# A change to a kernel

A Trainium2 kernel in raw Bass. Each change is traced through the code before it is run; then its result is given, and at the end why.

## The kernel

This version passes the check below. Parts that the changes do not touch are left out, as marked.

~~~python
import math
from contextlib import ExitStack
import numpy as np
import concourse.bass as bass
from concourse import mybir
def macaron_kernel(nc, x, W_in, b_in, conv_w, conv_b, W_xp, b_xp, W_dt, b_dt, A_log, D_skip, W_out, b_out,
                   alpha, beta, Wg, W1, W2, W3, Ws1, Ws2, Ws3, out):
    F32, BF16, U32 = mybir.dt.float32, mybir.dt.bfloat16, mybir.dt.uint32
    ALU, ACT = mybir.AluOpType, mybir.ActivationFunctionType
    BATCH, LEN, C = x.shape
    E, _, H = W1.shape
    HS = Ws1.shape[1]
    DI = W_in.shape[1] // 2
    NS = A_log.shape[1]
    TAPS = conv_w.shape[2]
    P = 128
    NSEQ = 2
    TG = NSEQ * LEN
    TILES = TG // P
    G = BATCH // NSEQ
    HALVES = DI // P
    EH = E * H
    NCHUNK = -(-(EH + HS) // P)
    ECHUNK = EH // P
    LAST = EH + HS - (NCHUNK - 1) * P
    SLOTS = 2 * NS
    DI_TG = HALVES * TG
    PAD = TAPS - 1
    LN_EPS, STD_EPS = 1e-5, 1e-6
    PARTS = 3
    KP = 32 * PARTS
    ORDER = list(range(ECHUNK, NCHUNK)) + list(range(ECHUNK))
    def rows(j):
        return LAST if j == NCHUNK - 1 else P
    PLAN = {
        1: ["gate_y"], 2: ["outproj"], 3: ["x1n", "outT"], 4: ["resid_ln"], 5: ["ln_scale"], 6: ["ln_out"],
        7: ["stats1"], 8: ["norm1"], 9: ["xT1"], 10: ["logits1"], 11: ["route1"], 12: ["weights1"], 13: ["wT1"],
        14: ["stats0"], 15: ["norm0"], 16: ["yT0"], 17: ["addy0", "xT0"], 18: ["stats2", "logits0"],
        19: ["norm2", "route0"], 20: ["xT2", "weights0"], 21: ["in0"], 22: ["in1"], 23: ["conv0", "in2"],
        24: ["conv1", "in3"], 25: ["dt0"], 26: ["dt1"], 27: ["xproj"], 28: ["bcparts", "wT0"],
        29: ["delta", "bcT"], 31: ["yT1", "addy1"],
    }
    UP0, UP1 = 0, 15
    MISC_ENTRY = ["xT0", "logits0", "wT0"]
    MISC_LEAD = ["yT0", "xT2", "in0", "in1", "in2", "in3", "dt0", "dt1", "xproj", "bcT"]
    MISC_TAIL = ["outproj", "outT", "xT1", "logits1", "wT1", "yT1"]
    def enters(k):
        return not isinstance(k, int) or 0 <= k + 2 < G
    def lead(k):
        return not isinstance(k, int) or 0 <= k + 1 < G
    def scans(k):
        return not isinstance(k, int) or 0 <= k < G
    def tail(k):
        return not isinstance(k, int) or k >= 1
    def misc_list(k):
        names = (enters(k) * MISC_ENTRY) + (lead(k) * MISC_LEAD) + (tail(k) * MISC_TAIL)
        return [n for s in range(SLOTS) for n in PLAN.get(s, []) if n in names]
    def before(k, names_of):
        if isinstance(k, int):
            return sum(len(names_of(i)) for i in range(-2, k))
        return sum(len(names_of(i)) for i in range(-2, 1)) + (k - 1) * len(names_of(1))
    def turn(k, name):
        return before(k, misc_list) + misc_list(k).index(name) + 1
    def turn_last(k, name):
        after = misc_list(k - 1 if isinstance(k, int) else 0)
        return before(k, misc_list) - (len(after) - 1 - after.index(name))
    def ffn_no(k, f):
        if isinstance(k, int) and k < 1:
            return k + 1
        if isinstance(k, int) and k >= G - 1:
            return 2 * (G - 1) + (k - (G - 1))
        return 2 * k + f
    def route_no(k, step):
        return ffn_no(k, 1) if step.endswith("1") else ffn_no(k + 1, 0)
    def fcount(k, f, per, n):
        return ffn_no(k, f) * per + n
    def f_parity(k, f):
        return ffn_no(k, f) % 2 if isinstance(k, int) else f
    def up_unit(k, slot):
        if UP0 <= slot < UP0 + NCHUNK and lead(k):
            return 0, slot - UP0
        if UP1 <= slot < UP1 + NCHUNK and tail(k):
            return 1, slot - UP1
        return None
    def gate_unit(k, slot):
        return up_unit(k, slot - 1) if slot else None
    def back_unit(k, slot):
        return up_unit(k, slot - 2) if slot > 1 else None
    def iterations(engine, body):
        body(-2, 0)
        body(-1, 1)
        body(0, 0)
        with engine.Fori(1, G - 3, 2) as k:
            body(k, 1)
            body(k + 1, 0)
        for k in range(G - 3, G + 1):
            body(k, k % 2)
    ctx = ExitStack()
    with ctx:
        def sb(name, shape, dt=F32):
            return ctx.enter_context(nc.sbuf_tensor(name, shape, dt))
        def pb(name, shape=(P, TG)):
            return ctx.enter_context(nc.psum_tensor(name, list(shape), F32))
        def sem(name):
            return ctx.enter_context(nc.semaphore(name))
        XS = 4
        xres = sb("xres", [P, XS, TILES, C])
# ... lines 108 to 115 left out
        conv_w_c = sb("conv_w_c", [P, HALVES, TAPS])
        conv_b_c = sb("conv_b_c", [P, HALVES])
        b_dt_c = sb("b_dt_c", [P, HALVES])
# ... lines 119 to 124 left out
        alpha_b = sb("alpha_b", [P, C])
        beta_b = sb("beta_b", [P, C])
# ... lines 127 to 129 left out
        sel_w = sb("sel_w", [KP, ECHUNK, P], BF16)
# ... lines 131 to 136 left out
        mv = [sb(f"mv{f}", [P, TILES, 2]) for f in range(2)]
        mv1 = sb("mvx", [P, 2, TILES, 2])
        rstd1 = sb("rstdx", [P, 2, TILES])
        mvr = sb("mvr", [P, TILES, 2])
        varp = sb("varp", [P, 4, TILES])
        rstd = [sb(f"rstd{f}", [P, TILES]) for f in range(2)]
        stdr = sb("stdr", [P, 3, TILES])
# ... lines 144 to 159 left out
        wT = [sb(f"wT{f}", [KP, TG], BF16) for f in range(2)]
        NSILU = 4
# ... lines 162 to 165 left out
        xin = sb("xin", [P, HALVES, NSEQ, PAD + LEN])
        conv = sb("conv", [P, HALVES, NSEQ, LEN])
        xconv = [sb(f"xconv{i}", [P, HALVES, TG]) for i in range(2)]
        zs = [sb(f"zs{i}", [P, HALVES, TG]) for i in range(2)]
        dpre = sb("dpre", [P, HALVES, TG])
        dtmp = sb("dtmp", [P, HALVES, TG])
        delta = [sb(f"delta{i}", [P, HALVES, TG]) for i in range(2)]
# ... lines 173 to 176 left out
        bcparts = sb("bcparts", [P, TILES, KP], BF16)
        bcT = [sb(f"bcT{i}", [KP, TG], BF16) for i in range(2)]
        NA, NC = 4, 4
# ... lines 180 to 187 left out
        rtok = sb("rtok", [P, TILES, C])
        ps_h1 = [pb("ps_h1a"), pb("ps_h1b")]
        ps_h2 = [pb("ps_h2a"), pb("ps_h2b")]
        ps_wb, ps_y, ps_bc, ps_m = (pb(n) for n in ("ps_wb", "ps_y", "ps_bc", "ps_m"))
# ... lines 192 to 199 left out
        misc_taken = sem("misc_taken")
# ... lines 201 to 206 left out
        h1_full, h2_full, wb_full = sem("h1_full"), sem("h2_full"), sem("wb_full")
        silu_done, mid_done, gate_done, down_done = sem("silu_done"), sem("mid_done"), sem("gate_done"), sem("down_done")
        y_taken = sem("y_taken")
        xin_ready, conv_ready, xconv_ready = sem("xin_ready"), sem("conv_ready"), sem("xconv_ready")
        zs_ready, logterm_ready, softplus_chain = sem("zs_ready"), sem("logterm_ready"), sem("softplus_chain")
        delta_ready, du_ready, bcparts_ready = sem("delta_ready"), sem("du_ready"), sem("bcparts_ready")
        decay_ready, b_full, c_full, crow_ready = sem("decay_ready"), sem("b_full"), sem("c_full"), sem("crow_ready")
        dbx_done, scan_done, prod_done, acc_done = sem("dbx_done"), sem("scan_done"), sem("prod_done"), sem("acc_done")
        yg_ready = sem("yg_ready")
        x_added = sem("x_added")
        dve_stats, dve_route, dve_conv, dve_bc, dve_fin = (sem(n) for n in (
            "dve_stats", "dve_route", "dve_conv", "dve_bc", "dve_fin"))
        class Chain:
            def __init__(self, engine, sem, per, number):
                self.engine, self.sem, self.per, self.at, self.n = engine, sem, per, number * per, 0
            def link(self, ins):
                self.n += 1
                ins.then_inc(self.sem, 1)
                self.engine.wait_ge(self.sem, self.at + self.n)
            def end(self):
                assert self.n == self.per, (self.n, self.per)
        N_CONSTS, N_MADE = 22, 19
        ROUTE_LINKS, FIN_LINKS = 13, 7
        block = ctx.enter_context(nc.Block())
        @block.sync
        def _(sp):
            def load(g, slot):
                sp.dma_start(xres[:, slot, :, :],
                             x[bass.ds(g * NSEQ, NSEQ)].rearrange("b (t p) c -> p (b t) c", p=P)).then_inc(x_loaded, 16)
            def store(g, slot, k):
                sp.wait_ge(misc_taken, turn(k, "yT1"))
                sp.wait_ge(x_loaded, 16 * min(g + XS, G) if isinstance(k, int) else 16 * (g + XS))
                sp.dma_start(out[bass.ds(g * NSEQ, NSEQ)].rearrange("b (t p) c -> p (b t) c", p=P),
                             xres[:, slot, :, :]).then_inc(x_stored, 16)
                sp.wait_ge(x_stored, 16 * (g + 1))
            for g in range(XS):
                load(g, g)
                sp.wait_ge(x_loaded, 16 * (g + 1))
            with sp.Fori(1, G - XS + 1) as k:
                store(k - 1, (k - 1) % XS, k)
                load(k - 1 + XS, (k - 1) % XS)
            for k in range(G - XS + 1, G + 1):
                store(k - 1, (k - 1) % XS, k)
        @block.gpsimd
        def _(pool):
            made = 0
            def made_one(ins):
                nonlocal made
                made += 1
                ins.then_inc(consts_made, 1)
                pool.wait_ge(consts_made, made)
# ... lines 258 to 280 left out
            def power(dst, src, exponent, ready, done, value):
                pool.wait_ge(ready, value)
                nc.gpsimd.tensor_tensor(dst, src, exponent, ALU.pow).then_inc(done, 1)
            def body(k, odd):
                for slot in range(SLOTS):
                    for step in PLAN.get(slot, []):
                        if step == "stats0" and enters(k):
                            power(rstd[0][:], varp[:, 0, :], pow_mhalf[:], var_ready[0], rstd_ready[0], k + 3)
                        elif step == "stats1" and tail(k):
                            power(rstd[1][:], varp[:, 1, :], pow_mhalf[:], var_ready[1], rstd_ready[1], k)
                        elif step == "stats2" and lead(k):
                            power(rstd1[:, 1 - odd, :], varp[:, 2, :], pow_mhalf[:], var_ready[2],
                                  rstd_ready[2], k + 2)
                        elif step == "resid_ln" and tail(k):
                            power(stdr[:, 0, :], varp[:, 3, :], pow_half[:], var_ready[3], rstd_ready[3], k)
                        elif (step == "route0" and enters(k)) or (step == "route1" and tail(k)):
                            n = route_no(k, step) + 1
                            pool.wait_ge(drop_ready, n)
                            nc.gpsimd.tensor_tensor(edrop[:], euler[:], drop[:], ALU.pow).then_inc(edrop_ready, 1)
                    if scans(k) and slot % 2 == 0:
                        s = slot // 2
                        c_all = crow[:, s % NC, :].unsqueeze(1).to_broadcast([P, HALVES, TG])
                        pool.wait_ge(scan_done, NS * k + s + 1)
                        pool.wait_ge(crow_ready, NS * k + s + 1)
                        if s == 0:
                            nc.gpsimd.tensor_tensor(yacc[odd][:], hist[:, s % 2, :, :], c_all, ALU.mult
                                                    ).then_inc(prod_done, 1)
                        else:
                            if s > 2 or not isinstance(k, int) or k > 0:
                                pool.wait_ge(acc_done, (NS - 1) * k + s - 2 + (s == 1))
                            nc.gpsimd.tensor_tensor(prod[:, s % 2, :, :], hist[:, s % 2, :, :], c_all, ALU.mult
                                                    ).then_inc(prod_done, 1)
                        if s > 1:
                            accumulate(k, odd, s - 1)
                        if s == NS - 1:
                            accumulate(k, odd, s)
            def accumulate(k, odd, s):
                pool.wait_ge(prod_done, NS * k + s + 1)
                if s > 1:
                    pool.wait_ge(acc_done, (NS - 1) * k + s - 1)
                nc.gpsimd.tensor_tensor(yacc[odd][:], yacc[odd][:], prod[:, s % 2, :, :], ALU.add
                                        ).then_inc(acc_done, 1)
            iterations(pool, body)
        @block.scalar
        def _(act):
            n_const = 0
            def const(dst, src):
                nonlocal n_const
                n_const += 1
                act.dma_start(dst, src).then_inc(consts_loaded, 16)
# ... lines 331 to 358 left out
            def take(k, name):
                act.wait_ge(misc_full, turn(k, name))
            def decays(g, par, states):
                for s in states:
                    if s >= NA or not isinstance(g, int) or g > 0:
                        act.wait_ge(scan_done, NS * g + s - NA + 1)
                    if s == 0:
                        act.wait_ge(delta_ready, g + 1)
                    for half in range(HALVES):
                        d = delta[par][:, half, :].rearrange("p (b t) -> p b t", b=NSEQ)
                        ins = nc.scalar.activation(decay[:, s % NA, half, :, 1:LEN], d[:, :, 1:LEN], ACT.Exp,
                                                   scale=a_neg[:, half, s:s + 1])
                    ins.then_inc(decay_ready, 1)
            def copy_c(g, s):
                act.wait_ge(c_full, NS * g + s + 1)
                if s >= NC or not isinstance(g, int) or g > 0:
                    act.wait_ge(prod_done, NS * g + s - NC + 1)
                nc.scalar.activation(crow[:, s % NC, :], ps_bc[:], ACT.Copy).then_inc(crow_ready, 1)
            def body(k, odd):
                nxt = 1 - odd
                for slot in range(SLOTS):
                    if slot == SLOTS - 2 and lead(k):
                        copy_c(k + 1, 0)
                    elif slot % 2 == 0 and scans(k) and slot < SLOTS - 2:
                        copy_c(k, slot // 2 + 1)
                    u = up_unit(k, slot)
                    if u is not None:
                        f, pos = u
                        r = rows(ORDER[pos])
# ... lines 388 to 394 left out
                    for step in PLAN.get(slot, []):
# ... lines 396 to 420 left out
                        elif step in ("in2", "in3") and lead(k):
                            half = int(step[2]) - HALVES
                            take(k, step)
                            nc.scalar.activation(zs[nxt][:, half, :], ps_m[:], ACT.Silu,
                                                 bias=b_in_c[:, HALVES + half:HALVES + half + 1]
                                                 ).then_inc(misc_taken, 1)
                        elif step in ("conv0", "conv1") and lead(k):
                            half = int(step[4])
                            act.wait_ge(conv_ready, HALVES * (k + 1) + half + 1)
                            nc.scalar.activation(xconv[nxt][:, half, :],
                                                 conv[:, half, :, :].rearrange("p b t -> p (b t)"), ACT.Silu,
                                                 bias=conv_b_c[:, half:half + 1]).then_inc(xconv_ready, 1)
                        elif step in ("dt0", "dt1") and lead(k):
                            half = int(step[2])
                            take(k, step)
                            nc.scalar.activation(dpre[:, half, :], ps_m[:], ACT.Identity,
                                                 bias=b_dt_c[:, half:half + 1]).then_inc(misc_taken, 1)
                            if half == HALVES - 1:
                                act.wait_ge(misc_taken, turn(k, "dt1"))
                                chain = Chain(act, softplus_chain, 2, k + 1)
                                chain.link(nc.scalar.activation(dtmp[:], dpre[:], ACT.Abs))
                                chain.link(nc.scalar.activation(dtmp[:], dtmp[:], ACT.Exp, scale=-1.0))
                                chain.end()
                                nc.scalar.activation(dtmp[:], dtmp[:], ACT.Ln, bias=1.0).then_inc(logterm_ready, 1)
                    if slot == SLOTS - 1 and lead(k):
                        decays(k + 1, nxt, range(NA // 2))
                    elif slot % 4 == 0 and slot + 4 < SLOTS and scans(k):
                        decays(k, odd, range(slot // 2 + 2, slot // 2 + 4))
            iterations(act, body)
        @block.vector
        def _(dve):
# ... lines 452 to 460 left out
            dve.wait_ge(pads_zero, 5)
            def plain_wait():
                dve.wait_ge(pads_zero, 5)
            def statistics(src, which, agg, signal_n, number, scale, shift):
                chain = Chain(dve, dve_stats, 2, number)
                for t in range(TILES):
                    ins = nc.vector.bn_stats(bnst[:, which, t, :], src[:, t, :])
                chain.link(ins)
                nc.vector.memset(carrier[:], 0.0)
                for t in range(TILES):
                    ins = nc.vector.bn_aggr(agg[:, t, :], bnst[:, which, t, :])
                chain.link(ins)
                chain.end()
                nc.vector.tensor_scalar(varp[:, which, :], agg[:, :, 1], scale, shift, ALU.mult, ALU.add
                                        ).then_inc(var_ready[which], 1)
            STATS = {"stats0": 0, "stats1": 1, "stats2": 2, "resid_ln": 3}
            def stats_list(k):
                there = {"stats0": enters(k), "stats1": tail(k), "stats2": lead(k), "resid_ln": tail(k)}
                return [STATS[n] for s in range(SLOTS) for n in PLAN.get(s, []) if there.get(n)]
            def stats_no(k, which):
                return before(k, stats_list) + stats_list(k).index(which)
            def normalise(dst, src, agg, inv):
                for t in range(TILES):
                    ins = nc.vector.tensor_scalar(dst[:, t, :], src[:, t, :], agg[:, t, 0:1], inv[:, t:t + 1],
                                                  ALU.subtract, ALU.mult)
                return ins
            def split(chain, whole, rem, rem2, parts, width):
                hi, md, lo = (parts[:, :, 32 * q:32 * q + width] for q in range(PARTS))
                chain.link(nc.vector.tensor_copy(hi, whole))
                chain.link(nc.vector.tensor_tensor(rem, whole, hi, ALU.subtract))
                chain.link(nc.vector.tensor_copy(md, rem))
                chain.link(nc.vector.tensor_tensor(rem2, rem, md, ALU.subtract))
                return nc.vector.tensor_copy(lo, rem2)
            route_chain = fin_chain = None
            def input_term(g, par, s):
                dve.wait_ge(b_full, NS * g + s + 1)
                if s == 0:
                    dve.wait_ge(du_ready, g + 1)
                nc.vector.tensor_tensor(dbx[:, s % 2, :, :], du[par][:],
                                        ps_bc[:].unsqueeze(1).to_broadcast([P, HALVES, TG]), ALU.mult
                                        ).then_inc(dbx_done, 1)
            def body(k, odd):
                nonlocal route_chain, fin_chain
                nxt = 1 - odd
                entering, ahead, behind = (k + 2) % XS, (k + 1) % XS, (k - 1) % XS if tail(k) else 0
                for slot in range(SLOTS):
# ... lines 507 to 545 left out
                    for step in PLAN.get(slot, []):
                        if step == "stats0" and enters(k):
                            plain_wait()
                            dve.wait_ge(x_loaded, 16 * (k + 3))
                            statistics(xres[:, entering, :, :], 0, mv[0], 0, stats_no(k, 0), 1.0, LN_EPS)
                        elif step == "stats1" and tail(k):
                            plain_wait()
                            dve.wait_ge(x_added, k)
                            statistics(xres[:, behind, :, :], 1, mv[1], 1, stats_no(k, 1), 1.0, LN_EPS)
                        elif step == "stats2" and lead(k):
                            plain_wait()
                            dve.wait_ge(misc_taken, turn(k, "yT0"))
                            statistics(xres[:, ahead, :, :], 2, mv1[:, nxt, :, :], 2, stats_no(k, 2), 1.0, LN_EPS)
                        elif step == "norm0" and enters(k):
                            dve.wait_ge(rstd_ready[0], k + 3)
                            normalise(xn[0], xres[:, entering, :, :], mv[0], rstd[0]).then_inc(norm_ready[0], 1)
# ... lines 562 to 606 left out
                        elif step == "addy0" and lead(k) or step == "addy1" and tail(k):
                            f = int(step[4])
                            dve.wait_ge(misc_full, turn(k, f"yT{f}"))
                            xr = xres[:, behind if f else ahead, :, :].rearrange("p t c -> p (t c)")
                            nc.vector.scalar_tensor_tensor(xr, ps_m[:], 0.5, xr, ALU.mult, ALU.add
                                                           ).then_inc(misc_taken, 1)
                        elif step in ("conv0", "conv1") and lead(k):
                            half = int(step[4])
                            acc = conv[:, half, :, :]
                            dve.wait_ge(misc_taken, turn(k, f"in{half}"))
                            chain = Chain(dve, dve_conv, TAPS - 1, HALVES * (k + 1) + half)
                            ins = nc.vector.tensor_scalar(acc, xin[:, half, :, 0:LEN], conv_w_c[:, half, 0:1], None,
                                                          ALU.mult)
                            for tap in range(1, TAPS):
                                chain.link(ins)
                                ins = nc.vector.scalar_tensor_tensor(acc, xin[:, half, :, tap:tap + LEN],
                                                                     conv_w_c[:, half, tap:tap + 1], acc,
                                                                     ALU.mult, ALU.add)
                            chain.end()
                            ins.then_inc(conv_ready, 1)
                        elif step == "delta" and lead(k):
                            dve.wait_ge(logterm_ready, k + 2)
                            nc.vector.scalar_tensor_tensor(delta[nxt][:], dpre[:], 0.0, dtmp[:], ALU.max, ALU.add
# ... lines 630 to 651 left out
                            nc.vector.tensor_tensor(yg[:], yg[:], zs[nxt][:], ALU.mult).then_inc(yg_ready, 1)
                            fin_chain = chain
                        elif step == "x1n" and tail(k):
                            normalise(rtok, xres[:, behind, :, :], mv1[:, nxt, :, :], rstd1[:, nxt, :]
                                      ).then_inc(dve_fin, 1)
                            fin_chain.n += 1
                            dve.wait_ge(dve_fin, fin_chain.at + fin_chain.n)
                        elif step == "resid_ln" and tail(k):
                            dve.wait_ge(misc_full, turn(k, "outT"))
                            r2 = rtok[:].rearrange("p t c -> p (t c)")
                            nc.vector.tensor_tensor(r2, r2, ps_m[:], ALU.add).then_inc(misc_taken, 1)
                            plain_wait()
                            dve.wait_ge(misc_taken, turn(k, "outT"))
                            statistics(rtok, 3, mvr, 3, stats_no(k, 3), C / (C - 1), 0.0)
                        elif step == "ln_scale" and tail(k):
                            chain = fin_chain
                            dve.wait_ge(rstd_ready[3], k)
                            chain.link(nc.vector.tensor_scalar(stdr[:, 1, :], stdr[:, 0, :], STD_EPS, None, ALU.add))
                            chain.link(nc.vector.reciprocal(stdr[:, 2, :], stdr[:, 1, :]))
                            chain.link(normalise(rtok, rtok, mvr, stdr[:, 2, :]))
                            chain.link(nc.vector.tensor_tensor(rtok[:], rtok[:],
                                                               alpha_b[:].unsqueeze(1).to_broadcast([P, TILES, C]),
                                                               ALU.mult))
                            chain.link(nc.vector.tensor_tensor(rtok[:], rtok[:],
                                                               beta_b[:].unsqueeze(1).to_broadcast([P, TILES, C]),
                                                               ALU.add))
                            chain.end()
                        elif step == "ln_out" and tail(k):
                            nc.vector.tensor_tensor(xres[:, behind, :, :], xres[:, behind, :, :], rtok[:], ALU.add
                                                    ).then_inc(x_added, 1)
            iterations(dve, body)
        @block.tensor
        def _(pe):
            pe.wait_ge(consts_loaded, 16 * N_CONSTS)
            pe.wait_ge(consts_made, N_MADE)
            def claim(k, name):
                n = turn(k, name) - 1
                if not isinstance(n, int) or n > 0:
                    pe.wait_ge(misc_taken, n)
            def to_rows(src, width, idn, dst):
                for t in range(TILES):
                    ins = nc.tensor.transpose(dst[0:width, t * P:(t + 1) * P], src[:, t, :] if len(src.shape) == 3
                                              else src[:, t * P:(t + 1) * P], idn[:])
                return ins
            def row_c(g, par, s):
                if s or not isinstance(g, int) or g > 0:
                    pe.wait_ge(dbx_done, NS * g + s)
                nc.tensor.matmul(ps_bc[:], sel_bc[:, NS + s, :], bcT[par][:], start=True, stop=True
                                 ).then_inc(c_full, 1)
            def row_b(g, par, s):
                pe.wait_ge(crow_ready, NS * g + s + 1)
                nc.tensor.matmul(ps_bc[:], sel_bc[:, s, :], bcT[par][:], start=True, stop=True).then_inc(b_full, 1)
            def body(k, odd):
                nxt = 1 - odd
                for slot in range(SLOTS):
                    if slot == SLOTS - 2 and lead(k):
                        pe.wait_ge(misc_taken, turn(k, "bcT"))
                        row_c(k + 1, nxt, 0)
                    elif slot == SLOTS - 1 and lead(k):
                        row_b(k + 1, nxt, 0)
                    elif scans(k) and slot < SLOTS - 2:
                        (row_b if slot % 2 else row_c)(k, odd, slot // 2 + 1)
                    g = gate_unit(k, slot)
                    if g is not None and ORDER[g[1]] < ECHUNK:
                        f, pos = g
                        if ORDER[pos] == 0:
                            pe.wait_ge(misc_taken, turn(k, "wT1") if f else turn_last(k, "wT0"))
                        pe.wait_ge(gate_done, fcount(k, f, NCHUNK, pos))
                        nc.tensor.matmul(ps_wb[:], sel_w[:, ORDER[pos], :], wT[f][:], start=True, stop=True
                                         ).then_inc(wb_full, 1)
                    u = up_unit(k, slot)
                    if u is not None:
                        f, pos = u
# ... lines 725 to 730 left out
                            pe.wait_ge(silu_done, n - 1)
                        nc.tensor.matmul(ps_h1[pos % 2][0:r, :], up_w[:, 0, j * P:j * P + r], xnT[f][:],
                                         start=True, stop=True).then_inc(h1_full, 1)
                    d = back_unit(k, slot)
                    if d is not None:
                        fd, posd = d
                        jd = ORDER[posd]
# ... lines 738 to 740 left out
                            pe.wait_ge(y_taken, ffn_no(k, fd))
                        nc.tensor.matmul(ps_y[:], down_w[0:rd, jd, :], gated[0:rd, (posd + NCHUNK * f_parity(k, fd)) % NSILU, :], start=(posd == 0),
                                         stop=(posd == NCHUNK - 1)).then_inc(down_done, 1)
                    if u is not None:
                        if not isinstance(n, int) or n >= 2:
                            pe.wait_ge(gate_done, n - 1)
                        nc.tensor.matmul(ps_h2[pos % 2][0:r, :], up_w[:, 1, j * P:j * P + r], xnT[f][:],
                                         start=True, stop=True).then_inc(h2_full, 1)
                    for step in PLAN.get(slot, []):
# ... lines 750 to 786 left out
                                                       stop=(half == HALVES - 1))
                            ins.then_inc(misc_full, 1)
                        elif step == "xproj" and lead(k):
                            claim(k, step)
                            for t in range(TILES):
                                for half in range(HALVES):
                                    ins = nc.tensor.matmul(ps_m[:, t * 2 * NS:(t + 1) * 2 * NS],
# ... lines 794 to 807 left out
_INS = ["x", "W_in", "b_in", "conv_w", "conv_b", "W_xp", "b_xp", "W_dt", "b_dt", "A_log", "D_skip", "W_out", "b_out",
        "alpha", "beta"]
_FFN = ["Wg", "W1", "W2", "W3", "Ws1", "Ws2", "Ws3"]
def kernel(**inputs):
# ... lines 812 to 815 left out
    for name in [f"L0_attn_{n}" for n in _INS] + [f"L0_ffn_{n}" for n in _FFN]:
        a = np.ascontiguousarray(inputs[name])
        arrays[name] = a
        args.append(nc.dram_tensor(name, a.shape, mybir.dt.from_np(a.dtype), kind="ExternalInput").ap())
    shape = arrays["L0_attn_x"].shape
    out = nc.dram_tensor("out", shape, mybir.dt.float32, kind="ExternalOutput").ap()
# ... lines 822 to 825 left out
~~~

## The check

Each version is built for the chip and then run in the instruction-level simulator with its race detector on. The run must end, and the outputs must be finite and agree with the reference within bounds. A version can fail by a data race, a semaphore race, a deadlock, NaN or inf, wrong values, a read of memory that it has not written, or a refusal by the build. The simulator fills memory that was never written with NaN and refuses most reads of bytes that still belong to an earlier tile. The race detector takes semaphore waits and drains, with what follows from them, as order. Queue order serves between TensorE's matmuls and transposes, except in the row-tile case below; on another engine it does not order a compute instruction's write after an earlier compute instruction's read, whatever the distance. It also counts as data races, when nothing orders them, two engines on one PSUM bank and 32-partition quadrant, reads included; two matmuls from different row tiles of one tiling mode into one bank and quadrant; and two Pool instructions in which different Q7 cores both read or both write the same 16 partitions, the cores being counted from each operand's start partition. A wait on an engine's compute instruction covers its earlier compute instructions. Most reads of SBUF or PSUM bytes last written under another tensor's name are refused, padding included.

## Change 1, to the kernel above

~~~diff
--- before.py
+++ after.py
@@ -33,14 +33,15 @@
     def rows(j):
         return LAST if j == NCHUNK - 1 else P
     PLAN = {
-        1: ["gate_y"], 2: ["outproj"], 3: ["x1n", "outT"], 4: ["resid_ln"], 5: ["ln_scale"], 6: ["ln_out"],
-        7: ["stats1"], 8: ["norm1"], 9: ["xT1"], 10: ["logits1"], 11: ["route1"], 12: ["weights1"], 13: ["wT1"],
-        14: ["stats0"], 15: ["norm0"], 16: ["yT0"], 17: ["addy0", "xT0"], 18: ["stats2", "logits0"],
-        19: ["norm2", "route0"], 20: ["xT2", "weights0"], 21: ["in0"], 22: ["in1"], 23: ["conv0", "in2"],
-        24: ["conv1", "in3"], 25: ["dt0"], 26: ["dt1"], 27: ["xproj"], 28: ["bcparts", "wT0"],
-        29: ["delta", "bcT"], 31: ["yT1", "addy1"],
+        1: ["gate_y"], 2: ["outproj"], 3: ["x1n", "outT"], 4: ["resid"], 5: ["stats3"], 6: ["stats0"],
+        7: ["ln_norm"], 8: ["norm0"], 11: ["stats1"], 12: ["norm1"], 13: ["xT1"], 14: ["xT0", "logits1"],
+        15: ["route1"], 16: ["yT0", "addy0"], 17: ["stats2", "weights1"], 18: ["norm2", "wT1", "logits0"],
+        19: ["route0", "xT2"], 20: ["in0"], 21: ["in1", "conv0a"], 22: ["in2", "conv0b", "conv1a"],
+        23: ["in3", "conv1b"], 24: ["dt0", "weights0"], 25: ["dt1"], 26: ["xproj", "bcparts"],
+        28: ["delta", "bcT"], 29: ["wT0"], 31: ["yT1", "addy1"],
     }
     UP0, UP1 = 0, 15
+    DECAYS = {0: 2, 4: 4, 8: 6, 12: 8, 16: 10, 20: 12, 22: 14}
     MISC_ENTRY = ["xT0", "logits0", "wT0"]
     MISC_LEAD = ["yT0", "xT2", "in0", "in1", "in2", "in3", "dt0", "dt1", "xproj", "bcT"]
     MISC_TAIL = ["outproj", "outT", "xT1", "logits1", "wT1", "yT1"]
@@ -213,7 +214,8 @@
         decay_ready, b_full, c_full, crow_ready = sem("decay_ready"), sem("b_full"), sem("c_full"), sem("crow_ready")
         dbx_done, scan_done, prod_done, acc_done = sem("dbx_done"), sem("scan_done"), sem("prod_done"), sem("acc_done")
         yg_ready = sem("yg_ready")
-        x_added = sem("x_added")
+        ln_ready, ln_scaled, ln_shifted = sem("ln_ready"), sem("ln_scaled"), sem("ln_shifted")
+        mamba_added = sem("mamba_added")
         dve_stats, dve_route, dve_conv, dve_bc, dve_fin = (sem(n) for n in (
             "dve_stats", "dve_route", "dve_conv", "dve_bc", "dve_fin"))
         class Chain:
@@ -226,7 +228,7 @@
             def end(self):
                 assert self.n == self.per, (self.n, self.per)
         N_CONSTS, N_MADE = 22, 19
-        ROUTE_LINKS, FIN_LINKS = 13, 7
+        ROUTE_LINKS, FIN_LINKS = 13, 4
         block = ctx.enter_context(nc.Block())
         @block.sync
         def _(sp):
@@ -282,6 +284,8 @@
                 pool.wait_ge(ready, value)
                 nc.gpsimd.tensor_tensor(dst, src, exponent, ALU.pow).then_inc(done, 1)
             def body(k, odd):
+                nxt = 1 - odd
+                behind = (k - 1) % XS if tail(k) else 0
                 for slot in range(SLOTS):
                     for step in PLAN.get(slot, []):
                         if step == "stats0" and enters(k):
@@ -291,12 +295,22 @@
                         elif step == "stats2" and lead(k):
                             power(rstd1[:, 1 - odd, :], varp[:, 2, :], pow_mhalf[:], var_ready[2],
                                   rstd_ready[2], k + 2)
-                        elif step == "resid_ln" and tail(k):
+                        elif step == "stats3" and tail(k):
                             power(stdr[:, 0, :], varp[:, 3, :], pow_half[:], var_ready[3], rstd_ready[3], k)
                         elif (step == "route0" and enters(k)) or (step == "route1" and tail(k)):
                             n = route_no(k, step) + 1
                             pool.wait_ge(drop_ready, n)
                             nc.gpsimd.tensor_tensor(edrop[:], euler[:], drop[:], ALU.pow).then_inc(edrop_ready, 1)
+                        elif step == "ln_norm" and tail(k):
+                            pool.wait_ge(ln_ready, k)
+                            nc.gpsimd.tensor_tensor(rtok[:], rtok[:], alpha_b[:].unsqueeze(1).to_broadcast(
+                                [P, TILES, C]), ALU.mult).then_inc(ln_scaled, 1)
+                            pool.wait_ge(ln_scaled, k)
+                            nc.gpsimd.tensor_tensor(rtok[:], rtok[:], beta_b[:].unsqueeze(1).to_broadcast(
+                                [P, TILES, C]), ALU.add).then_inc(ln_shifted, 1)
+                            pool.wait_ge(ln_shifted, k)
+                            nc.gpsimd.tensor_tensor(xres[:, behind, :, :], xres[:, behind, :, :], rtok[:], ALU.add
+                                                    ).then_inc(mamba_added, 1)
                     if scans(k) and slot % 2 == 0:
                         s = slot // 2
                         c_all = crow[:, s % NC, :].unsqueeze(1).to_broadcast([P, HALVES, TG])
@@ -381,6 +395,9 @@
                         copy_c(k + 1, 0)
                     elif slot % 2 == 0 and scans(k) and slot < SLOTS - 2:
                         copy_c(k, slot // 2 + 1)
+                    if "dt1" in PLAN.get(slot - 1, []) and lead(k):
+                        act.wait_ge(softplus_chain, (HALVES + 1) * (k + 2))
+                        nc.scalar.activation(dtmp[:], dtmp[:], ACT.Ln, bias=1.0).then_inc(logterm_ready, 1)
                     u = up_unit(k, slot)
                     if u is not None:
                         f, pos = u
@@ -424,7 +441,7 @@
                             nc.scalar.activation(zs[nxt][:, half, :], ps_m[:], ACT.Silu,
                                                  bias=b_in_c[:, HALVES + half:HALVES + half + 1]
                                                  ).then_inc(misc_taken, 1)
-                        elif step in ("conv0", "conv1") and lead(k):
+                        elif step in ("conv0b", "conv1b") and lead(k):
                             half = int(step[4])
                             act.wait_ge(conv_ready, HALVES * (k + 1) + half + 1)
                             nc.scalar.activation(xconv[nxt][:, half, :],
@@ -433,19 +450,18 @@
                         elif step in ("dt0", "dt1") and lead(k):
                             half = int(step[2])
                             take(k, step)
+                            nc.scalar.activation(dtmp[:, half, :], ps_m[:], ACT.Abs,
+                                                 bias=b_dt_c[:, half:half + 1]).then_inc(softplus_chain, 1)
                             nc.scalar.activation(dpre[:, half, :], ps_m[:], ACT.Identity,
                                                  bias=b_dt_c[:, half:half + 1]).then_inc(misc_taken, 1)
                             if half == HALVES - 1:
-                                act.wait_ge(misc_taken, turn(k, "dt1"))
-                                chain = Chain(act, softplus_chain, 2, k + 1)
-                                chain.link(nc.scalar.activation(dtmp[:], dpre[:], ACT.Abs))
-                                chain.link(nc.scalar.activation(dtmp[:], dtmp[:], ACT.Exp, scale=-1.0))
-                                chain.end()
-                                nc.scalar.activation(dtmp[:], dtmp[:], ACT.Ln, bias=1.0).then_inc(logterm_ready, 1)
+                                act.wait_ge(softplus_chain, (HALVES + 1) * (k + 2) - 1)
+                                nc.scalar.activation(dtmp[:], dtmp[:], ACT.Exp, scale=-1.0
+                                                     ).then_inc(softplus_chain, 1)
                     if slot == SLOTS - 1 and lead(k):
                         decays(k + 1, nxt, range(NA // 2))
-                    elif slot % 4 == 0 and slot + 4 < SLOTS and scans(k):
-                        decays(k, odd, range(slot // 2 + 2, slot // 2 + 4))
+                    elif slot in DECAYS and scans(k):
+                        decays(k, odd, range(DECAYS[slot], DECAYS[slot] + 2))
             iterations(act, body)
         @block.vector
         def _(dve):
@@ -461,7 +477,7 @@
             dve.wait_ge(pads_zero, 5)
             def plain_wait():
                 dve.wait_ge(pads_zero, 5)
-            def statistics(src, which, agg, signal_n, number, scale, shift):
+            def statistics(src, which, agg, number, scale, shift):
                 chain = Chain(dve, dve_stats, 2, number)
                 for t in range(TILES):
                     ins = nc.vector.bn_stats(bnst[:, which, t, :], src[:, t, :])
@@ -473,9 +489,9 @@
                 chain.end()
                 nc.vector.tensor_scalar(varp[:, which, :], agg[:, :, 1], scale, shift, ALU.mult, ALU.add
                                         ).then_inc(var_ready[which], 1)
-            STATS = {"stats0": 0, "stats1": 1, "stats2": 2, "resid_ln": 3}
+            STATS = {"stats0": 0, "stats1": 1, "stats2": 2, "stats3": 3}
             def stats_list(k):
-                there = {"stats0": enters(k), "stats1": tail(k), "stats2": lead(k), "resid_ln": tail(k)}
+                there = {"stats0": enters(k), "stats1": tail(k), "stats2": lead(k), "stats3": tail(k)}
                 return [STATS[n] for s in range(SLOTS) for n in PLAN.get(s, []) if there.get(n)]
             def stats_no(k, which):
                 return before(k, stats_list) + stats_list(k).index(which)
@@ -491,7 +507,7 @@
                 chain.link(nc.vector.tensor_copy(md, rem))
                 chain.link(nc.vector.tensor_tensor(rem2, rem, md, ALU.subtract))
                 return nc.vector.tensor_copy(lo, rem2)
-            route_chain = fin_chain = None
+            route_chain = fin_chain = conv_chain = conv_last = None
             def input_term(g, par, s):
                 dve.wait_ge(b_full, NS * g + s + 1)
                 if s == 0:
@@ -500,7 +516,7 @@
                                         ps_bc[:].unsqueeze(1).to_broadcast([P, HALVES, TG]), ALU.mult
                                         ).then_inc(dbx_done, 1)
             def body(k, odd):
-                nonlocal route_chain, fin_chain
+                nonlocal route_chain, fin_chain, conv_chain, conv_last
                 nxt = 1 - odd
                 entering, ahead, behind = (k + 2) % XS, (k + 1) % XS, (k - 1) % XS if tail(k) else 0
                 for slot in range(SLOTS):
@@ -547,15 +563,15 @@
                         if step == "stats0" and enters(k):
                             plain_wait()
                             dve.wait_ge(x_loaded, 16 * (k + 3))
-                            statistics(xres[:, entering, :, :], 0, mv[0], 0, stats_no(k, 0), 1.0, LN_EPS)
+                            statistics(xres[:, entering, :, :], 0, mv[0], stats_no(k, 0), 1.0, LN_EPS)
                         elif step == "stats1" and tail(k):
                             plain_wait()
-                            dve.wait_ge(x_added, k)
-                            statistics(xres[:, behind, :, :], 1, mv[1], 1, stats_no(k, 1), 1.0, LN_EPS)
+                            dve.wait_ge(mamba_added, k)
+                            statistics(xres[:, behind, :, :], 1, mv[1], stats_no(k, 1), 1.0, LN_EPS)
                         elif step == "stats2" and lead(k):
                             plain_wait()
                             dve.wait_ge(misc_taken, turn(k, "yT0"))
-                            statistics(xres[:, ahead, :, :], 2, mv1[:, nxt, :, :], 2, stats_no(k, 2), 1.0, LN_EPS)
+                            statistics(xres[:, ahead, :, :], 2, mv1[:, nxt, :, :], stats_no(k, 2), 1.0, LN_EPS)
                         elif step == "norm0" and enters(k):
                             dve.wait_ge(rstd_ready[0], k + 3)
                             normalise(xn[0], xres[:, entering, :, :], mv[0], rstd[0]).then_inc(norm_ready[0], 1)
@@ -610,20 +626,25 @@
                             xr = xres[:, behind if f else ahead, :, :].rearrange("p t c -> p (t c)")
                             nc.vector.scalar_tensor_tensor(xr, ps_m[:], 0.5, xr, ALU.mult, ALU.add
                                                            ).then_inc(misc_taken, 1)
-                        elif step in ("conv0", "conv1") and lead(k):
+                        elif step in ("conv0a", "conv1a") and lead(k):
                             half = int(step[4])
                             acc = conv[:, half, :, :]
                             dve.wait_ge(misc_taken, turn(k, f"in{half}"))
-                            chain = Chain(dve, dve_conv, TAPS - 1, HALVES * (k + 1) + half)
-                            ins = nc.vector.tensor_scalar(acc, xin[:, half, :, 0:LEN], conv_w_c[:, half, 0:1], None,
-                                                          ALU.mult)
-                            for tap in range(1, TAPS):
-                                chain.link(ins)
-                                ins = nc.vector.scalar_tensor_tensor(acc, xin[:, half, :, tap:tap + LEN],
-                                                                     conv_w_c[:, half, tap:tap + 1], acc,
-                                                                     ALU.mult, ALU.add)
-                            chain.end()
-                            ins.then_inc(conv_ready, 1)
+                            conv_chain = Chain(dve, dve_conv, TAPS - 1, HALVES * (k + 1) + half)
+                            conv_chain.link(nc.vector.tensor_scalar(acc, xin[:, half, :, 0:LEN],
+                                                                    conv_w_c[:, half, 0:1], None, ALU.mult))
+                            conv_last = nc.vector.scalar_tensor_tensor(acc, xin[:, half, :, 1:1 + LEN],
+                                                                       conv_w_c[:, half, 1:2], acc, ALU.mult, ALU.add)
+                        elif step in ("conv0b", "conv1b") and lead(k):
+                            half = int(step[4])
+                            acc = conv[:, half, :, :]
+                            for tap in range(2, TAPS):
+                                conv_chain.link(conv_last)
+                                conv_last = nc.vector.scalar_tensor_tensor(acc, xin[:, half, :, tap:tap + LEN],
+                                                                           conv_w_c[:, half, tap:tap + 1], acc,
+                                                                           ALU.mult, ALU.add)
+                            conv_chain.end()
+                            conv_last.then_inc(conv_ready, 1)
                         elif step == "delta" and lead(k):
                             dve.wait_ge(logterm_ready, k + 2)
                             nc.vector.scalar_tensor_tensor(delta[nxt][:], dpre[:], 0.0, dtmp[:], ALU.max, ALU.add
@@ -652,33 +673,23 @@
                             nc.vector.tensor_tensor(yg[:], yg[:], zs[nxt][:], ALU.mult).then_inc(yg_ready, 1)
                             fin_chain = chain
                         elif step == "x1n" and tail(k):
-                            normalise(rtok, xres[:, behind, :, :], mv1[:, nxt, :, :], rstd1[:, nxt, :]
-                                      ).then_inc(dve_fin, 1)
-                            fin_chain.n += 1
-                            dve.wait_ge(dve_fin, fin_chain.at + fin_chain.n)
-                        elif step == "resid_ln" and tail(k):
+                            fin_chain.link(normalise(rtok, xres[:, behind, :, :], mv1[:, nxt, :, :],
+                                                     rstd1[:, nxt, :]))
+                        elif step == "resid" and tail(k):
                             dve.wait_ge(misc_full, turn(k, "outT"))
                             r2 = rtok[:].rearrange("p t c -> p (t c)")
                             nc.vector.tensor_tensor(r2, r2, ps_m[:], ALU.add).then_inc(misc_taken, 1)
+                        elif step == "stats3" and tail(k):
                             plain_wait()
                             dve.wait_ge(misc_taken, turn(k, "outT"))
-                            statistics(rtok, 3, mvr, 3, stats_no(k, 3), C / (C - 1), 0.0)
-                        elif step == "ln_scale" and tail(k):
+                            statistics(rtok, 3, mvr, stats_no(k, 3), C / (C - 1), 0.0)
+                        elif step == "ln_norm" and tail(k):
                             chain = fin_chain
                             dve.wait_ge(rstd_ready[3], k)
                             chain.link(nc.vector.tensor_scalar(stdr[:, 1, :], stdr[:, 0, :], STD_EPS, None, ALU.add))
                             chain.link(nc.vector.reciprocal(stdr[:, 2, :], stdr[:, 1, :]))
-                            chain.link(normalise(rtok, rtok, mvr, stdr[:, 2, :]))
-                            chain.link(nc.vector.tensor_tensor(rtok[:], rtok[:],
-                                                               alpha_b[:].unsqueeze(1).to_broadcast([P, TILES, C]),
-                                                               ALU.mult))
-                            chain.link(nc.vector.tensor_tensor(rtok[:], rtok[:],
-                                                               beta_b[:].unsqueeze(1).to_broadcast([P, TILES, C]),
-                                                               ALU.add))
                             chain.end()
-                        elif step == "ln_out" and tail(k):
-                            nc.vector.tensor_tensor(xres[:, behind, :, :], xres[:, behind, :, :], rtok[:], ALU.add
-                                                    ).then_inc(x_added, 1)
+                            normalise(rtok, rtok, mvr, stdr[:, 2, :]).then_inc(ln_ready, 1)
             iterations(dve, body)
         @block.tensor
         def _(pe):
@@ -704,21 +715,6 @@
             def body(k, odd):
                 nxt = 1 - odd
                 for slot in range(SLOTS):
-                    if slot == SLOTS - 2 and lead(k):
-                        pe.wait_ge(misc_taken, turn(k, "bcT"))
-                        row_c(k + 1, nxt, 0)
-                    elif slot == SLOTS - 1 and lead(k):
-                        row_b(k + 1, nxt, 0)
-                    elif scans(k) and slot < SLOTS - 2:
-                        (row_b if slot % 2 else row_c)(k, odd, slot // 2 + 1)
-                    g = gate_unit(k, slot)
-                    if g is not None and ORDER[g[1]] < ECHUNK:
-                        f, pos = g
-                        if ORDER[pos] == 0:
-                            pe.wait_ge(misc_taken, turn(k, "wT1") if f else turn_last(k, "wT0"))
-                        pe.wait_ge(gate_done, fcount(k, f, NCHUNK, pos))
-                        nc.tensor.matmul(ps_wb[:], sel_w[:, ORDER[pos], :], wT[f][:], start=True, stop=True
-                                         ).then_inc(wb_full, 1)
                     u = up_unit(k, slot)
                     if u is not None:
                         f, pos = u
@@ -731,6 +727,13 @@
                             pe.wait_ge(silu_done, n - 1)
                         nc.tensor.matmul(ps_h1[pos % 2][0:r, :], up_w[:, 0, j * P:j * P + r], xnT[f][:],
                                          start=True, stop=True).then_inc(h1_full, 1)
+                    if slot == SLOTS - 2 and lead(k):
+                        pe.wait_ge(misc_taken, turn(k, "bcT"))
+                        row_c(k + 1, nxt, 0)
+                    elif slot == SLOTS - 1 and lead(k):
+                        row_b(k + 1, nxt, 0)
+                    elif scans(k) and slot < SLOTS - 2:
+                        (row_b if slot % 2 else row_c)(k, odd, slot // 2 + 1)
                     d = back_unit(k, slot)
                     if d is not None:
                         fd, posd = d
@@ -741,6 +744,14 @@
                             pe.wait_ge(y_taken, ffn_no(k, fd))
                         nc.tensor.matmul(ps_y[:], down_w[0:rd, jd, :], gated[0:rd, (posd + NCHUNK * f_parity(k, fd)) % NSILU, :], start=(posd == 0),
                                          stop=(posd == NCHUNK - 1)).then_inc(down_done, 1)
+                    g = gate_unit(k, slot)
+                    if g is not None and ORDER[g[1]] < ECHUNK:
+                        f, pos = g
+                        if ORDER[pos] == 0:
+                            pe.wait_ge(misc_taken, turn(k, "wT1") if f else turn_last(k, "wT0"))
+                        pe.wait_ge(gate_done, fcount(k, f, NCHUNK, pos))
+                        nc.tensor.matmul(ps_wb[:], sel_w[:, ORDER[pos], :], wT[f][:], start=True, stop=True
+                                         ).then_inc(wb_full, 1)
                     if u is not None:
                         if not isinstance(n, int) or n >= 2:
                             pe.wait_ge(gate_done, n - 1)
@@ -787,6 +798,7 @@
                                                        stop=(half == HALVES - 1))
                             ins.then_inc(misc_full, 1)
                         elif step == "xproj" and lead(k):
+                            pe.wait_ge(xconv_ready, HALVES * (k + 2))
                             claim(k, step)
                             for t in range(TILES):
                                 for half in range(HALVES):
~~~

### Trace

1. Hunks in order:
- PLAN is rescheduled and DECAYS added. This alters every `turn` on `misc_full`/`misc_taken` (bank ps_m) and `stats_no`.
- Semaphores: x_added goes; ln_ready, ln_scaled, ln_shifted, mamba_added arrive. FIN_LINKS goes from 7 to 4.
- Pool: `behind`, and three tensor_tensor on rtok, alpha_b, beta_b, xres.
- ACT: Ln moves to the slot after dt1, Abs reads ps_m per half, softplus_chain has three counts per group, decays follow DECAYS.
- DVE: `statistics` loses an argument, each conv is split in two steps, the layer norm is shortened.
- PE: h1 now precedes row_c/row_b; the gate block (ps_wb) moves between the down matmul and the h2 matmul; xproj waits on xconv_ready.

2. PLAN order. In a full middle trip the misc list becomes outproj, outT, xT1, xT0, logits1, yT0, wT1, logits0, xT2, in0..in3, dt0, dt1, xproj, bcT, wT0, yT1. The `for step in PLAN.get(slot, [])` loops run in this same order, and `claim` waits for turn−1. At k=-2 only xT0, logits0, wT0 exist, so `turn_last(-1,"wT0")` = 3−0 = 3. For a symbolic k, misc_list(0) ends with wT0, so the wait is for all of the previous body's turns, yT1 included. That is stricter, but yT1 is taken by `addy1` in the earlier body, so it can be met.

3. wT1 at slot 18: does a gate ask for it sooner? The first expert gate is at slot 16 + (NCHUNK − ECHUNK), before the slot's PLAN steps. With one or two shared chunks it would wait before the transpose is issued. The sizes come from inputs that are not printed, so this stays undecided.

4. Layer norm on Pool. DVE normalise raises ln_ready; Pool waits `ln_ready, k`, then ln_scaled, then ln_shifted, each count one per tail body from k=1. stats1 waits `mamba_added, k`, which also orders the next x1n write of rtok and the later writes of mvr and stdr. The operands are all SBUF, legal for Pool. alpha_b reaches Pool through the DVE's wait on ln_ready if the DVE waits for constants in its left-out prologue; the DVE read alpha_b before, after those lines. Links: gate_y had 7−6=1; now 1+1+2=4, which agrees.

5. Pool cycle? Pool slot 5 does stats3, slot 6 stats0 and then product 3, slot 7 waits ln_ready. DVE ln_norm needs `rstd_ready[3], k`, raised at Pool slot 5. No loop is formed there.

6. Softplus counts. At k=-1: Abs gives 1 and 2, Exp waits 3·1−1=2 and gives 3, Ln waits 3. At k=0: 4, 5, 6. The next group's Abs rewrites dtmp after `act.wait_ge(delta_ready, g + 1)` in decays at slot 31, so the delta read is over. misc_taken sits on the Identity after Abs, and a wait on it covers Abs.

7. Conv. With TAPS=4, say, conv0a links one, conv0b links two: 3 = TAPS−1. conv0b finishes before conv1a rebinds `conv_chain`, both in slot 22's order. ACT reads after `conv_ready`. Closed.

8. DECAYS at slot 22: states 14, 15 wait scan_done up to 16g+12, scan 11. ACT has already issued copy_c(12), its silu and the in2 step by then. The scan lines are left out; nothing printed shows the DVE needing a later ACT instruction.

9. PE order: h1 ahead of row_c waits `silu_done, n - 1`, a unit two back. The gate wait is `fcount(k, f, NCHUNK, pos)`, earlier units only. Waits alone look sound, but which names does the moved block bind?
- The u block: `f, pos = u`, then h1 goes to `ps_h1[pos % 2]`.
- Later, the moved block: `f, pos = g`.
- Then h2: `nc.tensor.matmul(ps_h2[pos % 2][0:r, :], up_w[:, 1, j * P:j * P + r], xnT[f][:]`.
Before the change `f, pos = u` came after `f, pos = g` and restored both. Now nothing rebinds them; the down block uses `fd, posd`.

10. Run it at k=-1, the first body with units (lead is true, f=0). Let S = NCHUNK − ECHUNK, the count of leading shared chunks. Slots 0..S: the gate unit is None or shared, `ORDER[g[1]] < ECHUNK` is false, and pos stays right. Slot S+1: u=(0,S+1), g=(0,S), ORDER[S]=0, so pos becomes S. The h2 of unit S+1 goes to `ps_h2[S % 2]`, the bank holding unit S, instead of the other. j and r keep unit S+1's values. This repeats for all later expert units, in every body and for f=1 in tail bodies. If NCHUNK is 15, f is also wrong at slot 15.

11. Is that write ordered after the DVE's reading of unit S? The h2 wait is `pe.wait_ge(gate_done, n - 1)`; with n = S+1 for this first FFN it asks for S gates, units 0..S−1. That suits the bank of unit n−2, not of unit n−1. The moved gate waits gate_done ≥ S, the same. wb_full for unit S is raised only just before, on PE itself, and its gate consumes it afterwards. The down matmul of the slot is unit S−1; its wait is in left-out lines, but needs unit S−1 only. So the printed waits leave unit S's consumer of ps_h2[S % 2] unordered against PE's overwrite. The PSUM page of the Trainium skill says the hardware neither arbitrates nor stalls when two engines use one bank and quadrant, and reports a collision.

12. Other results of the same fault: the consumer of unit S+1 would read the stale bank (S+1)%2, giving wrong finite values. The bank has been written by an earlier unit (unit 0 or a later shared one where S≥1), so NaN is not what comes first. The exact consumer lines (DVE 507–545) are left out, yet h2_full, mid_done and gate_done show another engine reading ps_h2 by unit parity.

13. Weighing: the rebinding of `pos` is certain and met in body −1, ahead of the possible wT1 stall of step 3, which belongs to tail bodies from k=1. The forecast is a data race on a ps_h2 bank, PE writing unit S+1 while unit S is still being read; wrong values would be the second face of it if the hidden lines happened to order the read.

Verdict before the run: it fails with a data race (chance of passing: 4 in 100).

### Result

The version failed with a data race.

~~~text
PsumBankConflict: PSUM bank conflict (core 0): DVE READ(ps_h2b) and the earlier PE WRITE(ps_h2b) both use PSUM bank 3, partitions 0-31, and nothing orders them: the earlier instruction is PE instruction #26 and engine DVE is only synchronized with PE instructions through #22.
Prior Instruction I-6468 :  PE Matmult wait:S[gate_done]>=3 out=[dt.float32@ps_h2b_set:[[512, 128], [1, 512]]] in=[dt.float32@xnT0_set:[[512, 128], [1, 512]], dt.float32@up_w_set+1888:[[3520, 128], [1, 128]]] start_tensor_calc=True stop_tensor_calc=True tile_size=(128, 128) tile_position=(0, 0)  update:S[h2_full]++1
Current Instruction I-2841 : DVE TensorTensor wait:S[h2_full]>=4 out=[dt.float32@mid_set+512:[[1024, 128], [1, 512]]] in=[dt.float32@silu_set+1536:[[2048, 128], [1, 512]], dt.float32@ps_h2b_set:[[512, 128], [1, 512]]] op=AluOpType.mult  update:S[mid_done]++1
~~~

## Trying a fix

Steps 9 to 11 found this: with S = 3, the matmul at `up_w_set+1888` is unit 4, its `pos` rebound to 3. It writes `ps_h2b` after `gate_done>=3`, while DVE still reads unit 3 there on `h2_full>=4`. The moved gate block needs its own names.

~~~diff
--- before.py
+++ after.py
@@ -747,9 +747,9 @@
                     g = gate_unit(k, slot)
                     if g is not None and ORDER[g[1]] < ECHUNK:
-                        f, pos = g
-                        if ORDER[pos] == 0:
-                            pe.wait_ge(misc_taken, turn(k, "wT1") if f else turn_last(k, "wT0"))
-                        pe.wait_ge(gate_done, fcount(k, f, NCHUNK, pos))
-                        nc.tensor.matmul(ps_wb[:], sel_w[:, ORDER[pos], :], wT[f][:], start=True, stop=True
+                        fg, posg = g
+                        if ORDER[posg] == 0:
+                            pe.wait_ge(misc_taken, turn(k, "wT1") if fg else turn_last(k, "wT0"))
+                        pe.wait_ge(gate_done, fcount(k, fg, NCHUNK, posg))
+                        nc.tensor.matmul(ps_wb[:], sel_w[:, ORDER[posg], :], wT[fg][:], start=True, stop=True
                                          ).then_inc(wb_full, 1)
                     if u is not None:
~~~

With `fg, posg`, the h2 matmul keeps its own unit's `f, pos`: unit 4 goes to `ps_h2a`, and `gate_done>=3` covers unit 2, that bank's last user. No count or space changes. With S = 3 the first f=1 expert gate stands at slot 19, after wT1's slot 18, so step 3's stall does not arise. Left-out lines and the rescheduled later bodies, which the early stop hid, are the remaining risk. Chance of passing: 88 in 100.

The patched version passed the check.

The run confirms that separate names cure the fault: the h2 matmul keeps its own `pos`, and its existing `gate_done` wait then covers its bank. It does not isolate the other hunks of the change, and the patched version was not run on a chip. No wait is added and the new PE order stays, so nothing is given up. The printed lines show no other block to mend; the down block already uses `fd, posd`.

## Why change 1 failed

The deciding rule, in the check and on the PSUM page of the Trainium skill, is that two engines on one bank and quadrant need an order. In the first kernel `f, pos = g` stood ahead of `f, pos = u`, which restored both names, so each h2 write met the bank that its wait had freed. A chip would be harmed: the page reports collisions with wrong data, and the product lands in the wrong bank whatever the timing.

The trace in hindsight. The forecast was right. Steps 9 to 11 decided it: the rebound `pos`, the write to `ps_h2[S % 2]` and the wait for S gates. Two side remarks are false, and neither bears on the verdict. Step 1 says that the new PLAN alters every `turn`, but in a full middle trip only xT0, logits1, wT1, bcT and wT0 change place. Step 4 speaks of the DVE's wait on ln_ready, but the DVE raises that semaphore and Pool waits on it.

The operand offset, which gives `j` = 1, and `gate_done>=3`, which gives unit 4, together settle step 3: S is 3, the stall feared there does not arise, and the patched version passed with those slots unchanged. With NCHUNK 14, the case of 15 in step 10 does not arise either. Step 11 took n = S+1 from left-out lines, and `gate_done>=3` bears it out. Step 12 leaned on left-out consumer lines; the DVE's read of `ps_h2b` for unit 3 fits it.

To carry over. When a block of Python that unpacks loop names such as `f, pos` is moved past another that unpacks the same names, check which binding each later use of those names takes, and whether the waits there still cover the earlier uses of the memory that it then touches.
